# A change to a kernel

A Trainium2 kernel in raw Bass. Each change is traced through the code before it is run; then its result is given, and at the end why.

## The inputs

From the reference program:

~~~python
kernel_name = 'mk_conv_seq_d2_conv_nhwc768_r4_d220d0'
~~~

The reference program's inputs, by name, type and shape:

~~~text
x: float32 [4, 16, 16, 192]
L0_conv_ln1_g: float32 [192]
L0_conv_ln1_b: float32 [192]
L0_conv_qkv_w: float32 [192, 576]
L0_conv_qkv_b: float32 [576]
L0_conv_proj_w: float32 [192, 192]
L0_conv_proj_b: float32 [192]
L0_conv_rel_pos_h: float32 [27, 16]
L0_conv_rel_pos_w: float32 [27, 16]
L0_conv_ln2_g: float32 [192]
L0_conv_ln2_b: float32 [192]
L0_conv_fc1_w: float32 [192, 768]
L0_conv_fc1_b: float32 [768]
L0_conv_fc2_w: float32 [768, 192]
L0_conv_fc2_b: float32 [192]
L1_conv_w1: float32 [2, 8, 24, 24]
L1_conv_b1: float32 [2, 8, 24]
L1_conv_w2: float32 [2, 8, 24, 24]
L1_conv_b2: float32 [2, 8, 24]
~~~

## The kernel

This version passes the check below. Parts that the changes do not touch are left out, as marked.

~~~python
from contextlib import ExitStack
import concourse.bass as bass
from concourse import mybir
import numpy as np
F32 = mybir.dt.float32
F32R = mybir.dt.float32r
ALU = mybir.AluOpType
ACT = mybir.ActivationFunctionType
AX = mybir.AxisListType
B, H, W, C = 4, 16, 16, 192
NH, HD, WS = 12, 16, 14
MLP = 768
EPS = 1e-6
CF = C // 2
NT = B * H * W // 128
HH = NH // 2
WIN = WS * WS
HWIN = WIN // 2
GC = B * WIN
QB, QR, QN = GC, GC + 128, GC + 256
PADB = (WS - 2) * WS
PADR = WS * (WS - 2) + (WS - 2) * 2
KB, KPB = GC, GC + 112
KR = KPB + PADB
KPR = KR + 128
KN = KPR + PADR
BIG = 1e30
NB = 8
BS = C // NB
SHRINK = 0.01
NW = 9
CAS = C + 2
# ... lines 33 to 39 left out
    def key(col, kh, kw):
        for part in range(2):
            k[64 + 2 * kh + part, col] = 1
            k[96 + 2 * kw + part, col] = 1
# ... lines 44 to 116 left out
def bank_order():
    count, place = [0] * 8, {}
    def add(key, bank):
        place[key] = (bank, count[bank])
        count[bank] += 1
    turn = [0]
    def rotate(keys):
        for key in keys:
            add(key, turn[0] % 8)
            turn[0] += 1
# ... lines 127 to 135 left out
            add(("S", h, u), u % 2)
            add(("E", h, u), 2 + u % 2)
        add(("pvg", h), 4 + h % 2)
        if h % 2 == 0:
            add(("pvw", h // 2), 6)
        add(("mx", h), 7)
    turn[0] = 0
    rotate([("eT", u, n) for u in range(2) for n in range(3)] + [("wT", n) for n in range(2)])
    rotate([("oT", f, bp) for bp in range(3) for f in range(2)])
    rotate([("pr", n) for n in range(4)])
    rotate([("mT", bp, f) for bp in range(2) for f in range(2)])
    rotate(["w2T", "w2p", "b2w"])
    rotate([("f1", n, m) for n in range(2) for m in range(6)])
    rotate([("f2", n) for n in range(4)])
    rotate([("fa", n, f) for n in range(4) for f in range(2)])
    rotate([("fb", n) for n in range(4)])
    rotate([("fc", f, p) for f in range(2) for p in range(2)])
    rotate([("m1", f, x, p) for f in range(2) for x in range(2) for p in range(2)])
    rotate([("m2", n) for n in range(3)])
# ... lines 155 to 158 left out
def build(nc, a):
    place = bank_order()
    ctx = ExitStack()
    with ctx:
        def sb(name, shape, dt=F32):
            return ctx.enter_context(nc.sbuf_tensor(name, shape, dt))
        def sem(name):
            return ctx.enter_context(nc.semaphore(name))
        bank = [ctx.enter_context(nc.psum_tensor(f"bank{i}", [128, 512], F32)) for i in range(8)]
        bank_full = [sem(f"bank_full{i}") for i in range(8)]
        bank_free = [sem(f"bank_free{i}") for i in range(8)]
        def ps(key):
            return bank[place[key][0]]
        def filled(key):
            return bank_full[place[key][0]]
        def emptied(key):
            return bank_free[place[key][0]]
        def is_full(key):
            return bank_full[place[key][0]], place[key][1] + 1
        def is_read(key):
            return bank_free[place[key][0]], place[key][1] + 1
        def is_free(key):
            return bank_free[place[key][0]], place[key][1]
        ident = sb("ident", [128, 128])
# ... lines 183 to 202 left out
        half4 = sb("half4", [CF, NB // 2])
        w12 = sb("w12", [CF, 2, 2, 2, BS])
        b1c = sb("b1c", [CF, 2, 2])
        b20c = sb("b20c", [CF, 2])
        b2r = sb("b2r", [128, 2, C])
        NOP = 4
        AHEAD = 2
# ... lines 210 to 213 left out
        def raw(t):
            return t.bitcast(F32)
        ARENA = 34200
        arena = sb("arena", [128, ARENA])
        with ExitStack() as scores:
            qop = scores.enter_context(nc.sbuf_tensor("qop", [128, NOP, QN], F32R))
            kop = scores.enter_context(nc.sbuf_tensor("kop", [128, NOP, KN], F32R))
# ... lines 221 to 236 left out
        (relc, q2, k2, relw, qf, h1t, vaug, ev, evw) = layout(
            (84, (2, 2, 2, QN), F32R),
            (CF, (2, 2, QN), F32R),
            (CF, (2, 2, KN), F32R),
            (CF, (2, WS, 84), F32),
            (CF, (2, 1024), F32),
# ... lines 243 to 257 left out
        (on, onw, rden, rdenw, ot, x1, x1b, x1n, h2t, gl, y) = layout(
            (HWIN, (2, B, C), F32),
            (128, (2, C), F32),
            (HWIN, (2, NH, B), F32),
            (128, (NH, 2), F32),
            (CF, (2, 1024), F32),
# ... lines 264 to 272 left out
        wsum, wbd, w2t, wps, wab, bsum, bs = layout(
            (CF, (2, 2, 2, BS), F32),
            (CF, (2, 2, 2, CF), F32),
            (CF, (2, 2, CF), F32),
            (CF, (2, CF), F32),
            (CF, (2, 2, CF), F32),
# ... lines 279 to 282 left out
        def over(at, rows, a, b):
            return later[0:rows, at:at + a * b].rearrange("p (a b) -> p a b", a=a)
# ... lines 285 to 304 left out
        late_in = sem("late_in")
# ... lines 306 to 328 left out
        rden_done = sem("rden_done")
        x1n_done = sem("x1n_done")
# ... lines 331 to 333 left out
        wsum_done = sem("wsum_done")
        wbd_done = sem("wbd_done")
        wps_done = sem("wps_done")
        bsum_done = sem("bsum_done")
# ... lines 338 to 346 left out
        GROUPS = [(0, 2 * WIN), (2 * WIN, 4 * WIN), (GC, QN)]
        def win(t, piece, b0, nb):
            if piece == "G":
                return t[:, b0 * WIN:(b0 + nb) * WIN].rearrange("p (b h w) -> p b h w", b=nb, h=WS)
            if piece == "B":
                return t[:, QB + b0 * 28:QB + (b0 + nb) * 28].rearrange("p (b h w) -> p b h w", b=nb, h=2)
            return t[:, QR + b0 * 32:QR + (b0 + nb) * 32].rearrange("p (b h w) -> p b h w", b=nb, h=H)
        def nat(t, piece, nb):
            v = t.rearrange("p (b h w) -> p b h w", b=nb, h=H)
            return {"G": v[:, :, 0:WS, 0:WS], "B": v[:, :, WS:H, 0:WS], "R": v[:, :, :, WS:W]}[piece]
# ... lines 357 to 388 left out
            def load_maxima(h):
                sp.wait_ge(*is_read(("mx", h)))
                sp.dma_start(raw(qop[126:128, h % NOP, 0:GC]), raw(maxg[:, h % 2])).then_inc(max_loaded[h % 2], 16)
                sp.dma_start(raw(qop[126:128, h % NOP, QB:QN]), raw(maxw[:, h % 2])).then_inc(max_loaded[h % 2], 16)
# ... lines 393 to 434 left out
        def _(pool):
# ... lines 436 to 448 left out
            def halves(row):
                return row.rearrange("n o -> (n o)").rearrange("(f p) -> p f", p=CF)
            for dst, src in (
# ... lines 452 to 465 left out
                    (w12[:, 1, 1], a["w2"][1].rearrange("(f n) i o -> (n i) f o", f=2))):
                pool.dma_start(dst, src, allow_slow_non_contiguous=True).then_inc(late_in, 16)
            for f in range(2):
                pool.wait_ge(*is_read(("k", f, 2)))
                for at, n in ((KPB + 16, PADB - 16), (KPR, PADR)):
                    nc.gpsimd.tensor_copy(k2[:, f, :, at:at + n],
                                          k2[:, f, :, KPB:KPB + 1].to_broadcast([CF, 2, n])).then_inc(k_padded, 1)
                for j in range(HH):
                    h = f * HH + j
                    o = h % NOP
                    if h == 0:
                        pool.wait_ge(rows_copied, 16 * 2 * (NOP - 1))
                    if h >= NOP:
                        pool.wait_ge(*is_full(("E", h - NOP, 4)))
                        pool.wait_ge(*is_full(("E", h - NOP, 5)))
                    for axis in range(2):
                        for p in range(2):
                            pool.wait_ge(*is_read(("rel", f, axis, p)))
                        pool.dma_start(raw(qop[64 + 32 * axis:92 + 32 * axis, o]),
                                       raw(relc[WS * j:WS * (j + 1), f, axis])).then_inc(r_loaded[o], 16)
            pool.wait_ge(late_in, 15 * 16)
            for t in range(NT):
                nc.gpsimd.tensor_tensor(xt[:, t], xt[:, t], pb[:], ALU.add).then_inc(xpb_done, 1)
            for i in range(2):
                pool.wait_ge(veps_done, 3 + i)
                nc.gpsimd.tensor_tensor(rstd[:, 1, 4 * i:4 * i + 4], veps[:, 1, 4 * i:4 * i + 4],
                                        mhalf[:, 0:4], ALU.pow).then_inc(rstd_done, 1)
            for n in range(4):
                pool.wait_ge(*is_read(("pr", n)))
                for t in (2 * n, 2 * n + 1):
                    nc.gpsimd.tensor_tensor(x1b[:, t], x1[:, t], f2b[:], ALU.add).then_inc(x1b_done, 1)
        def normalised(eng, key, f, bp, into):
            eng.wait_ge(*is_full(key))
            for piece in "GBR":
                ins = into(win(h1t[:, f], piece, 2 * bp, 2), nat(ps(key)[0:CF, :], piece, 2))
            ins.then_inc(emptied(key), 1)
        def outputs_read(eng, copy, f, bp):
            key = ("oT", f, bp)
            eng.wait_ge(*is_full(key))
            if bp < 2:
                ins = copy(nat(ot[:, f, 512 * bp:512 * bp + 512], "G", 2),
                           ps(key)[0:CF, 0:2 * WIN].rearrange("p (b h w) -> p b h w", b=2, h=WS))
            else:
                copy(nat(ot[:, f], "B", B), ps(key)[0:CF, 0:112].rearrange("p (b h w) -> p b h w", b=B, h=2))
                ins = copy(nat(ot[:, f], "R", B),
                           ps(key)[0:CF, 128:256].rearrange("p (b h w) -> p b h w", b=B, h=H))
            ins.then_inc(emptied(key), 1)
        def fa_read(eng, copy, n, f):
            key = ("fa", n, f)
            eng.wait_ge(*is_full(key))
            src = ps(key)[0:CF, 0:400].rearrange("p (t m) -> p t m", t=2)
            dst = ya[:, f].rearrange("p (m g) -> p m g", m=16)[:, :, 16 * n:16 * n + 16]
            copy(dst.rearrange("p m (t h) -> p t m h", t=2),
                 src[:, :, 0:128].rearrange("p t (m h) -> p t m h", m=16))
            dst = an[:, f].rearrange("p (v g) -> p v g", v=NW)[:, :, 16 * n:16 * n + 16]
            copy(dst.rearrange("p v (t h) -> p t v h", t=2),
                 src[:, :, 128:200].rearrange("p t (v h) -> p t v h", v=NW)).then_inc(emptied(key), 1)
        def ia_read(eng, copy, n, f):
            key = ("ia", f, n)
            eng.wait_ge(*is_full(key))
            dst = iv[:, f].rearrange("p (m g) -> p m g", m=16)
            if n < 2:
                copy(dst[:, :, 28 * n:28 * n + 28].rearrange("p m (t g) -> p t m g", t=2),
                     ps(key)[0:CF, 0:448].rearrange("p (t m g) -> p t m g", t=2, m=16)).then_inc(emptied(key), 1)
            else:
                copy(dst[:, :, 56:64],
                     ps(key)[0:CF, 0:128].rearrange("p (m g) -> p m g", m=16)).then_inc(emptied(key), 1)
        def pair(key):
            return ps(key)[:, 0:2 * CAS].rearrange("p (j c) -> p j c", j=2)
        def k_places(key, f, g, part):
            c0, c1 = GROUPS[g]
            src = ps(key)[0:CF, 0:c1 - c0]
            if g < 2:
                return k2[:, f, part, c0:c1], src
            dst = k2[:, f, part, KB:KB + 2 * (KR - KB)].rearrange("p (g c) -> p g c", g=2)[:, :, 0:128]
            return dst, src.rearrange("p (g c) -> p g c", g=2)
        @block.scalar
        def _(act):
# ... lines 544 to 589 left out
            for n in range(NH + 3):
                m = n - 2
                for u in range(6):
                    if u == 1 and 1 <= n <= NH:
                        h = n - 1
                        key = ("mx", h)
                        act.wait_ge(*is_full(key))
                        if h >= 2:
                            act.wait_ge(max_loaded[h % 2], 32 * (h // 2))
                        nc.scalar.copy(maxg[:, h % 2], ps(key)[0:16, 0:HWIN])
                        nc.scalar.copy(maxw[:, h % 2], ps(key)[0:4, 128:256]).then_inc(emptied(key), 1)
                    if 0 <= m < NH:
                        key = ("E", m, u)
                        act.wait_ge(*is_full(key))
                        src = ps(key)
                        if u < 4:
                            if m >= 1:
                                act.wait_ge(*is_full(("pvg", m - 1)))
                            nc.scalar.activation(pg[:, u], src[0:HWIN, 0:2 * WIN], ACT.Exp).then_inc(emptied(key), 1)
                        else:
                            if m >= 2:
                                act.wait_ge(*is_full(("pvw", m // 2 - 1)))
                            dst, r0, r1 = (pwb, 112, 84) if u == 4 else (pwr, 128, 96)
                            nc.scalar.activation(dst[0:r0, m % 2, 0:128], src[0:r0, 0:128], ACT.Exp)
                            nc.scalar.activation(dst[0:r1, m % 2, 128:384], src[0:r1, 128:384],
                                                 ACT.Exp).then_inc(emptied(key), 1)
                    if u == 1 and 0 <= m - 1 < NH:
                        key = ("pvg", m - 1)
                        act.wait_ge(*is_full(key))
                        nc.scalar.copy(ev[:, m - 1], ps(key)[:, 0:WIN]).then_inc(emptied(key), 1)
            for bp in range(3):
                outputs_read(act, nc.scalar.copy, 0, bp)
            act.wait_ge(late_in, 15 * 16)
            for bp in range(2):
                key = ("mT", bp, 0)
                act.wait_ge(*is_full(key))
                nc.scalar.activation(h2t[:, 0, 512 * bp:512 * bp + 512], ps(key)[0:CF, :], ACT.Identity,
                                     scale=ln2[:, 0, 0:1], bias=ln2[:, 0, 1:2]).then_inc(emptied(key), 1)
            for n in range(2):
                for m in range(6):
                    key = ("f1", n, m)
                    act.wait_ge(*is_full(key))
                    nc.scalar.activation(gl[:, m, 512 * n:512 * n + 512], ps(key)[:, :], ACT.Gelu,
                                         bias=f1b[:, m:m + 1]).then_inc(emptied(key), 1)
            for n in range(4):
                fa_read(act, nc.scalar.copy, n, 0)
            for n in range(4):
                key = ("fb", n)
                act.wait_ge(*is_full(key))
                nc.scalar.copy(fbp[:, 2 * n:2 * n + 2], pair(key)[:, :, 0:C]).then_inc(fb_kept, 1)
            for f in range(2):
                for x in range(2):
                    for p in range(2):
                        key = ("m1", f, x, p)
                        act.wait_ge(*is_full(key))
                        c0, c1 = ((0, 252), (252, 576))[p]
                        nc.scalar.activation(o1[:, x, f, c0:c1], ps(key)[0:CF, 0:c1 - c0], ACT.Relu,
# ... lines 647 to 649 left out
            for n in (0, 2):
                key = ("ib", n)
                act.wait_ge(*is_full(key))
                nc.scalar.copy(ibq[:, 2 * n:2 * n + 2], pair(key)).then_inc(emptied(key), 1)
        @block.vector
        def _(dve):
            def norm_stats(ln, i, src):
                for t in range(4 * i, 4 * i + 4):
                    ins = nc.vector.bn_stats(stats[:, ln, t], src[:, t])
                ins.then_inc(stats_done, 1)
                dve.wait_ge(stats_done, 2 * ln + i + 1)
                for t in range(4 * i, 4 * i + 4):
                    ins = nc.vector.bn_aggr(mv[:, ln, t], stats[:, ln, t])
                ins.then_inc(mean_done, 1)
                dve.wait_ge(mean_done, 2 * ln + i + 1)
                nc.vector.tensor_scalar(veps[:, ln, 4 * i:4 * i + 4], mv[:, ln, 4 * i:4 * i + 4, 1], EPS, None,
                                        ALU.add).then_inc(veps_done, 1)
# ... lines 667 to 696 left out
            for f in range(2):
                for g, (c0, c1) in enumerate(GROUPS):
                    key = ("q", f, g)
                    dve.wait_ge(q_high, 3 * f + g + 1)
                    nc.vector.scalar_tensor_tensor(q2[:, f, 1, c0:c1], ps(key)[0:CF, 0:c1 - c0], bqkv[:, f:f + 1],
                                                   q2[:, f, 0, c0:c1].bitcast(F32), ALU.add,
                                                   ALU.subtract).then_inc(emptied(key), 1)
                for g in range(3):
                    key = ("k", f, g)
# ... lines 706 to 708 left out
                    nc.vector.scalar_tensor_tensor(dst, src, bk4[:, f:f + 1], high.bitcast(F32), ALU.add,
                                                   ALU.subtract).then_inc(emptied(key), 1)
                for axis in range(2):
                    for p in range(2):
# ... lines 713 to 722 left out
            for n in range(6):
# ... lines 724 to 726 left out
                t = 2 * n if n < 4 else 4 + n
                nc.vector.tensor_tensor(
                    vaug[0:rows, t:t + tiles, :, 0:HD],
                    ps(key)[0:rows, 0:tiles * C].rearrange("p (t h d) -> p t h d", t=tiles, h=NH),
                    bv[0:rows, None].to_broadcast([rows, tiles, C]).rearrange("p t (h d) -> p t h d", h=NH),
                    ALU.add).then_inc(emptied(key), 1)
            dve.wait_ge(set_up, 5)
            for n in range(NH + 3):
                for u in range(6):
                    if n < NH:
                        key = ("S", n, u)
                        dve.wait_ge(*is_full(key))
                        if u == 0 and n >= 2:
# ... lines 740 to 744 left out
                                                AX.X, ALU.max, negate=True).then_inc(emptied(key), 1)
                    if u == 1 and 4 <= n <= NH + 2 and n % 2 == 0:
                        i = (n - 4) // 2
                        key = ("pvw", i)
                        dve.wait_ge(*is_full(key))
                        nc.vector.tensor_copy(evw[:, i], ps(key)[:, 0:128]).then_inc(emptied(key), 1)
                if n < NH:
                    dve.wait_ge(*is_read(("S", n, 4)))
                    dve.wait_ge(*is_read(("S", n, 5)))
                    if n >= 2:
                        dve.wait_ge(*is_full(("mx", n - 2)))
                    whole, parts = negmax[:, n % 2], negmax2[:, n % 2]
                    nc.vector.tensor_copy(parts[:, 0:8].bitcast(F32R), whole[:, 0:8])
                    nc.vector.tensor_copy(parts[:, 16:18].bitcast(F32R), whole[:, 8:10]).then_inc(max_high, 1)
                    dve.wait_ge(max_high, n + 1)
                    nc.vector.tensor_tensor(parts[:, 8:16], whole[:, 0:8], parts[:, 0:8], ALU.subtract)
                    nc.vector.tensor_tensor(parts[:, 18:20], whole[:, 8:10], parts[:, 16:18],
                                            ALU.subtract).then_inc(max_split, 1)
            recips = 0
            for u in range(2):
                for n in range(3):
                    key = ("eT", u, n)
                    dve.wait_ge(*is_full(key))
                    src = ps(key)[0:HWIN, :].rearrange("p (h b d) -> p h b d", h=4, b=B)
                    rd = rden[:, u, 4 * n:4 * n + 4]
                    nc.vector.reciprocal(rd, src[:, :, :, HD]).then_inc(rden_done, 1)
                    recips += 1
                    dve.wait_ge(rden_done, recips)
                    nc.vector.tensor_tensor(
                        on[:, u].rearrange("p b (h d) -> p h b d", h=NH)[:, 4 * n:4 * n + 4], src[:, :, :, 0:HD],
                        rd[:, :, :, None].to_broadcast([HWIN, 4, B, HD]), ALU.mult).then_inc(emptied(key), 1)
            for n, hs in enumerate((8, 4)):
                key = ("wT", n)
                dve.wait_ge(*is_full(key))
                src = ps(key)[:, 0:64 * hs].rearrange("p (h g d) -> p h g d", h=hs, g=2)
                rd = rdenw[:, 8 * n:8 * n + hs]
                nc.vector.reciprocal(rd, src[:, :, :, HD]).then_inc(rden_done, 1)
                recips += 1
                dve.wait_ge(rden_done, recips)
                ins = nc.vector.tensor_tensor(
                    onw.rearrange("p g (h d) -> p h g d", h=NH)[:, 8 * n:8 * n + hs], src[:, :, :, 0:HD],
                    rd[:, :, :, None].to_broadcast([128, hs, 2, HD]), ALU.mult)
                ins.then_inc(emptied(key), 1)
            for bp in range(3):
                outputs_read(dve, nc.vector.tensor_copy, 1, bp)
            dve.wait_ge(xpb_done, NT)
            for n in range(4):
                key = ("pr", n)
                dve.wait_ge(*is_full(key))
                nc.vector.tensor_tensor(x1[:, 2 * n:2 * n + 2], ps(key)[:, 0:2 * C].rearrange("p (t c) -> p t c", t=2),
                                        xt[:, 2 * n:2 * n + 2], ALU.add).then_inc(emptied(key), 1)
                if n % 2:
                    dve.wait_ge(*is_read(("pr", n - 1)))
                    dve.wait_ge(*is_read(("pr", n)))
                    norm_stats(1, n // 2, x1)
            for i in range(2):
                dve.wait_ge(rstd_done, 3 + i)
                for t in range(4 * i, 4 * i + 4):
                    ins = nc.vector.tensor_scalar(x1n[:, t], x1[:, t], mv[:, 1, t, 0:1], rstd[:, 1, t:t + 1],
                                                  ALU.subtract, ALU.mult)
                ins.then_inc(x1n_done, 1)
            dve.wait_ge(late_in, 15 * 16)
            for bp in range(2):
                key = ("mT", bp, 1)
                dve.wait_ge(*is_full(key))
                nc.vector.tensor_scalar(h2t[:, 1, 512 * bp:512 * bp + 512], ps(key)[0:CF, :], ln2[:, 1, 0:1],
                                        ln2[:, 1, 1:2], ALU.mult, ALU.add).then_inc(emptied(key), 1)
            for i in range(2):
                nc.vector.tensor_tensor(wsum[:, i, 0], w12[:, i, 0], w12[:, i, 1], ALU.add).then_inc(wsum_done, 1)
                nc.vector.tensor_tensor(wsum[:, i, 1], w12[:, i, 0], w12[:, i, 1], ALU.subtract).then_inc(wsum_done, 1)
            dve.wait_ge(wsum_done, 4)
            for i in range(2):
                for x in range(2):
                    nc.vector.tensor_tensor(
                        wbd[:, i, x].rearrange("p f (n o) -> p f n o", n=NB // 2),
                        wsum[:, i, x, :, None].to_broadcast([CF, 2, NB // 2, BS]),
                        half4[:, None, :, None].to_broadcast([CF, 2, NB // 2, BS]), ALU.mult).then_inc(wbd_done, 1)
            dve.wait_ge(wbd_done, 4)
            nc.vector.tensor_tensor(wps[:], wbd[:, 1, 0], wbd[:, 1, 1], ALU.add).then_inc(wps_done, 1)
            nc.vector.tensor_tensor(bsum, b2r[:, 0], b2r[:, 1], ALU.add).then_inc(bsum_done, 1)
            dve.wait_ge(*is_full("w2T"))
            nc.vector.tensor_copy(w2t.rearrange("p x f c -> p (x f c)"), ps("w2T")[0:CF, 0:4 * CF]).then_inc(emptied("w2T"), 1)
            dve.wait_ge(*is_full("w2p"))
            dve.wait_ge(wps_done, 1)
            nc.vector.tensor_tensor(wab[:, 0], ps("w2p")[0:CF, 0:2 * CF].rearrange("p (f c) -> p f c", f=2),
                                    wbd[:, 1, 0], ALU.add)
            nc.vector.tensor_tensor(wab[:, 1], ps("w2p")[0:CF, 2 * CF:4 * CF].rearrange("p (f c) -> p f c", f=2),
                                    wps[:], ALU.add).then_inc(emptied("w2p"), 1)
            dve.wait_ge(*is_full("b2w"))
            dve.wait_ge(bsum_done, 1)
            nc.vector.tensor_tensor(bs, ps("b2w")[:, 0:C], bsum, ALU.add).then_inc(emptied("b2w"), 1)
            dve.wait_ge(x1b_done, NT)
            for n in range(4):
                key = ("f2", n)
                dve.wait_ge(*is_full(key))
                nc.vector.tensor_tensor(y[:, 2 * n:2 * n + 2], ps(key)[:, 0:2 * C].rearrange("p (t c) -> p t c", t=2),
                                        x1b[:, 2 * n:2 * n + 2], ALU.add).then_inc(emptied(key), 1)
            for n in range(4):
                fa_read(dve, nc.vector.tensor_copy, n, 1)
# ... lines 844 to 852 left out
            for n in range(3):
# ... lines 854 to 857 left out
                nc.vector.tensor_tensor(sm[0:rows, t], ps(key)[0:rows, 0:tiles * C].rearrange("p (t c) -> p t c", t=tiles),
                                        bs[0:rows, None].to_broadcast([rows, tiles, C]), ALU.add).then_inc(emptied(key), 1)
                dve.wait_ge(*is_read(key))
                nc.vector.tensor_scalar(sc[0:rows, t], sm[0:rows, t], -SHRINK, SHRINK, ALU.max,
                                        ALU.min).then_inc(clipped, 1)
                dve.wait_ge(clipped, n + 1)
                nc.vector.tensor_tensor(ss[0:rows, t], sm[0:rows, t], sc[0:rows, t], ALU.subtract).then_inc(shrunk, 1)
            for n in range(3):
                ia_read(dve, nc.vector.tensor_copy, n, 1)
# ... lines 867 to 879 left out
        def _(pe):
# ... lines 881 to 972 left out
            def values_g(h, c):
                key = ("pvg", h)
                if c == 0:
                    pe.wait_ge(*is_free(key))
                    pe.wait_ge(*is_read(("E", h, 2)))
                    pe.wait_ge(*is_read(("E", h, 3)))
                for b in range(B):
                    ins = mm(ps(key)[32 * b:32 * b + 32, 0:WIN], vaug[0:HWIN, 2 * b + c, h],
                             pg[:, b, WIN * c:WIN * c + WIN], start=c == 0, stop=c == 1)
                if c == 1:
                    ins.then_inc(filled(key), 1)
            def values_w(i):
                key = ("pvw", i)
                pe.wait_ge(*is_free(key))
                pe.wait_ge(*is_read(("E", 2 * i + 1, 4)))
                pe.wait_ge(*is_read(("E", 2 * i + 1, 5)))
                for c in range(3):
                    for e in range(2):
                        for g, (src, own, pad) in enumerate(((pwb, 112, 84), (pwr, 128, 96))):
                            rows, tile = (own, 8 + g) if c == 0 else (pad, 10)
                            q0 = 32 * (2 * e + g)
                            ins = mm(ps(key)[q0:q0 + 32, 0:128], vaug[0:rows, tile, 2 * i + e],
                                     src[0:rows, e, 128 * c:128 * c + 128], start=c == 0, stop=c == 2)
                ins.then_inc(filled(key), 1)
            def max_rows(h):
                key = ("mx", h)
                pe.wait_ge(*is_free(key))
                pe.wait_ge(max_split, h + 1)
                nc.tensor.transpose(ps(key)[0:16, 0:HWIN], negmax2[0:HWIN, h % 2, 0:16], ident[0:HWIN, 0:HWIN])
                nc.tensor.transpose(ps(key)[0:4, 128:256], negmax2[:, h % 2, 16:20], ident[:]).then_inc(filled(key), 1)
            pe.wait_ge(*is_read(("v", 5)))
            pe.wait_ge(v_padded, 1)
            pe.wait_ge(set_up, 6)
            pe.wait_ge(rows_set, 2)
            pe.wait_ge(rows_copied, 16 * 2 * (NOP - 1))
            for n in range(NH + 3):
                m = n - 2
# ... lines 1010 to 1018 left out
                    if u == 0 and second and m >= 1:
                        values_g(m - 1, 1)
                    if u == 1 and m >= 2 and m % 2 == 0:
                        values_w(m // 2 - 1)
                    if u == 5 and second:
                        values_g(m, 0)
                if m == NH - 1:
                    values_g(m, 1)
            for u in range(2):
                for n in range(3):
                    key = ("eT", u, n)
                    pe.wait_ge(*is_free(key))
                    pe.wait_ge(*is_read(("pvg", 4 * n + 3)))
                    for i in range(4):
                        ins = nc.tensor.transpose(ps(key)[0:HWIN, 128 * i:128 * i + 128],
                                                  ev[:, 4 * n + i, HWIN * u:HWIN * u + HWIN], ident[:])
                    ins.then_inc(filled(key), 1)
            for n, hp in enumerate((range(0, 4), range(4, 6))):
                key = ("wT", n)
                pe.wait_ge(*is_free(key))
                pe.wait_ge(*is_read(("pvw", hp[-1])))
                for i, p in enumerate(hp):
                    ins = nc.tensor.transpose(ps(key)[:, 128 * i:128 * i + 128], evw[:, p], ident[:])
                ins.then_inc(filled(key), 1)
            for bp in range(3):
                for f in range(2):
                    key = ("oT", f, bp)
                    pe.wait_ge(*is_free(key))
                    for k in [("eT", u, n) for u in range(2) for n in range(3)] if bp < 2 else [("wT", 0), ("wT", 1)]:
                        pe.wait_ge(*is_read(k))
                    for i in range(4 if bp < 2 else 2):
                        if bp < 2:
                            b, u = 2 * bp + i // 2, i % 2
                            ins = nc.tensor.transpose(ps(key)[0:CF, HWIN * i:HWIN * i + HWIN],
                                                      on[:, u, b, CF * f:CF * f + CF], ident[0:HWIN, 0:HWIN])
                        else:
                            ins = nc.tensor.transpose(ps(key)[0:CF, 128 * i:128 * i + 128],
                                                      onw[:, i, CF * f:CF * f + CF], ident[:])
                    ins.then_inc(filled(key), 1)
            pe.wait_ge(late_in, 15 * 16)
            pe.wait_ge(weights_in, 48)
            for bp in range(3):
                for f in range(2):
                    pe.wait_ge(*is_read(("oT", f, bp)))
            for n in range(4):
                key = ("pr", n)
                pe.wait_ge(*is_free(key))
                for t in range(2):
                    for c in range(2):
                        ins = mm(ps(key)[:, C * t:C * t + C], ot[:, c, 128 * (2 * n + t):128 * (2 * n + t) + 128],
                                 wproj[:, c], start=c == 0, stop=c == 1)
                ins.then_inc(filled(key), 1)
            for bp in range(2):
                pe.wait_ge(x1n_done, bp + 1)
                for f in range(2):
                    key = ("mT", bp, f)
                    pe.wait_ge(*is_free(key))
                    for t in range(4):
                        ins = nc.tensor.transpose(ps(key)[0:CF, 128 * t:128 * t + 128],
                                                  x1n[:, 4 * bp + t, CF * f:CF * f + CF], ident[:])
                    ins.then_inc(filled(key), 1)
            pe.wait_ge(wbd_done, 4)
            pe.wait_ge(*is_free("w2T"))
            for i in range(4):
                ins = nc.tensor.transpose(ps("w2T")[0:CF, CF * i:CF * i + CF], wbd[:, 1, i // 2, i % 2],
                                          ident[0:CF, 0:CF])
            ins.then_inc(filled("w2T"), 1)
            pe.wait_ge(*is_free("w2p"))
            pe.wait_ge(*is_read("w2T"))
            for i in range(4):
                ins = mm(ps("w2p")[0:CF, CF * i:CF * i + CF], w2t[:, i // 2, i % 2], wbd[:, 1, 1, i % 2],
                         start=True, stop=True)
            ins.then_inc(filled("w2p"), 1)
            pe.wait_ge(*is_free("b2w"))
            for f in range(2):
                ins = mm(ps("b2w")[:, CF * f:CF * f + CF], b20c[:, f:f + 1].to_broadcast([CF, 128]), wbd[:, 1, 1, f],
                         start=True, stop=True)
            ins.then_inc(filled("b2w"), 1)
            for n in range(2):
                for f in range(2):
                    pe.wait_ge(*is_read(("mT", n, f)))
                for m in range(6):
                    key = ("f1", n, m)
                    pe.wait_ge(*is_free(key))
                    for c in range(2):
                        ins = mm(ps(key)[:, :], wf1[:, c, 128 * m:128 * m + 128], h2t[:, c, 512 * n:512 * n + 512],
                                 start=c == 0, stop=c == 1)
                    ins.then_inc(filled(key), 1)
            for n in range(4):
                key = ("f2", n)
                pe.wait_ge(*is_free(key))
                for m in range(6):
                    pe.wait_ge(*is_read(("f1", n // 2, m)))
                for t in range(2):
                    for m in range(6):
                        ins = mm(ps(key)[:, C * t:C * t + C], gl[:, m, 128 * (2 * n + t):128 * (2 * n + t) + 128],
                                 wf2[:, m], start=m == 0, stop=m == 5)
                ins.then_inc(filled(key), 1)
            pe.wait_ge(tables_in, 6 * 16)
            for n in range(4):
                pe.wait_ge(*is_read(("f2", n)))
                for f in range(2):
                    key = ("fa", n, f)
                    pe.wait_ge(*is_free(key))
                    for t in range(2):
                        ins = mm(ps(key)[0:CF, 200 * t:200 * t + 200], y[:, 2 * n + t, CF * f:CF * f + CF], fw,
                                 start=True, stop=True)
                    ins.then_inc(filled(key), 1)
            for n in range(4):
                for f in range(2):
                    pe.wait_ge(*is_read(("fa", n, f)))
            for n in range(4):
                key = ("fb", n)
                pe.wait_ge(*is_free(key))
                for t in range(2):
                    for f in range(2):
# ... lines 1135 to 1159 left out
                        def tiles(t):
                            return t[:, :, 28 * p:28 * p + 28].rearrange("p v (t g) -> p t v g", t=2)
# ... lines 1162 to 1219 left out
_INS = {"x": "x", "L0_conv_ln1_g": "ln1_g", "L0_conv_ln1_b": "ln1_b", "L0_conv_qkv_w": "qkv_w",
# ... lines 1221 to 1224 left out
def kernel(**inputs):
# ... lines 1226 to 1230 left out
    for name, v in {**given, **tables()}.items():
        arrays[f"in_{name}"] = v
        aps[name] = nc.dram_tensor(f"in_{name}", v.shape, mybir.dt.from_np(v.dtype), kind="ExternalInput").ap()
    aps["scratch"] = nc.dram_tensor("scratch", (B, H, W, C), F32, kind="Internal").ap()
    aps["out"] = nc.dram_tensor("out_dram", (B, H, W, C), F32, kind="ExternalOutput").ap()
# ... lines 1236 to 1239 left out
~~~

## The check

Each version is built for the chip and then run in the instruction-level simulator with its race detector on. The run must end, and the outputs must be finite and agree with the reference within bounds. A version can fail by a data race, a semaphore race, a deadlock, NaN or inf, wrong values, a read of memory that it has not written, or a refusal by the build. The simulator fills memory that was never written with NaN and refuses most reads of bytes that still belong to an earlier tile.

## Change 1, to the kernel above

~~~diff
--- before.py
+++ after.py
@@ -139,13 +139,19 @@
         if h % 2 == 0:
             add(("pvw", h // 2), 6)
         add(("mx", h), 7)
-    turn[0] = 0
-    rotate([("eT", u, n) for u in range(2) for n in range(3)] + [("wT", n) for n in range(2)])
-    rotate([("oT", f, bp) for bp in range(3) for f in range(2)])
+    for n in range(2):
+        for u in range(2):
+            add(("eT", u, n), u)
+    add(("wT", 0), 0)
+    turn[0] = 1
+    rotate([("wT", 1), ("eT", 0, 2), ("eT", 1, 2)])
+    rotate([("oT", f, bp) for bp in (2, 0, 1) for f in range(2)])
     rotate([("pr", n) for n in range(4)])
-    rotate([("mT", bp, f) for bp in range(2) for f in range(2)])
     rotate(["w2T", "w2p", "b2w"])
-    rotate([("f1", n, m) for n in range(2) for m in range(6)])
+    rotate([("mT", 0, f) for f in range(2)])
+    rotate([("f1", 0, m) for m in range(4)])
+    rotate([("mT", 1, f) for f in range(2)])
+    rotate([("f1", 0, m) for m in range(4, 6)] + [("f1", 1, m) for m in range(6)])
     rotate([("f2", n) for n in range(4)])
     rotate([("fa", n, f) for n in range(4) for f in range(2)])
     rotate([("fb", n) for n in range(4)])
@@ -487,6 +493,19 @@
             for t in range(NT):
                 nc.gpsimd.tensor_tensor(xt[:, t], xt[:, t], pb[:], ALU.add).then_inc(xpb_done, 1)
             for i in range(2):
+                nc.gpsimd.tensor_tensor(wsum[:, i, 0], w12[:, i, 0], w12[:, i, 1], ALU.add).then_inc(wsum_done, 1)
+                nc.gpsimd.tensor_tensor(wsum[:, i, 1], w12[:, i, 0], w12[:, i, 1], ALU.subtract).then_inc(wsum_done, 1)
+            pool.wait_ge(wsum_done, 4)
+            for i in range(2):
+                for x in range(2):
+                    nc.gpsimd.tensor_tensor(
+                        wbd[:, i, x].rearrange("p f (n o) -> p f n o", n=NB // 2),
+                        wsum[:, i, x, :, None].to_broadcast([CF, 2, NB // 2, BS]),
+                        half4[:, None, :, None].to_broadcast([CF, 2, NB // 2, BS]), ALU.mult).then_inc(wbd_done, 1)
+            pool.wait_ge(wbd_done, 4)
+            nc.gpsimd.tensor_tensor(wps[:], wbd[:, 1, 0], wbd[:, 1, 1], ALU.add).then_inc(wps_done, 1)
+            nc.gpsimd.tensor_tensor(bsum, b2r[:, 0], b2r[:, 1], ALU.add).then_inc(bsum_done, 1)
+            for i in range(2):
                 pool.wait_ge(veps_done, 3 + i)
                 nc.gpsimd.tensor_tensor(rstd[:, 1, 4 * i:4 * i + 4], veps[:, 1, 4 * i:4 * i + 4],
                                         mhalf[:, 0:4], ALU.pow).then_inc(rstd_done, 1)
@@ -617,16 +636,21 @@
                         key = ("pvg", m - 1)
                         act.wait_ge(*is_full(key))
                         nc.scalar.copy(ev[:, m - 1], ps(key)[:, 0:WIN]).then_inc(emptied(key), 1)
-            for bp in range(3):
+            for bp in (2, 0, 1):
                 outputs_read(act, nc.scalar.copy, 0, bp)
+            act.wait_ge(*is_full("w2T"))
+            nc.scalar.copy(w2t.rearrange("p x f c -> p (x f c)"), ps("w2T")[0:CF, 0:4 * CF]).then_inc(emptied("w2T"), 1)
             act.wait_ge(late_in, 15 * 16)
-            for bp in range(2):
+            def shifted_0(bp):
                 key = ("mT", bp, 0)
                 act.wait_ge(*is_full(key))
                 nc.scalar.activation(h2t[:, 0, 512 * bp:512 * bp + 512], ps(key)[0:CF, :], ACT.Identity,
                                      scale=ln2[:, 0, 0:1], bias=ln2[:, 0, 1:2]).then_inc(emptied(key), 1)
+            shifted_0(0)
             for n in range(2):
                 for m in range(6):
+                    if (n, m) == (0, 4):
+                        shifted_0(1)
                     key = ("f1", n, m)
                     act.wait_ge(*is_full(key))
                     nc.scalar.activation(gl[:, m, 512 * n:512 * n + 512], ps(key)[:, :], ACT.Gelu,
@@ -730,6 +754,24 @@
                     ps(key)[0:rows, 0:tiles * C].rearrange("p (t h d) -> p t h d", t=tiles, h=NH),
                     bv[0:rows, None].to_broadcast([rows, tiles, C]).rearrange("p t (h d) -> p t h d", h=NH),
                     ALU.add).then_inc(emptied(key), 1)
+            recips = [0]
+            def over_sums(key, src, rd, dst):
+                dve.wait_ge(*is_full(key))
+                nc.vector.reciprocal(rd, src[:, :, :, HD]).then_inc(rden_done, 1)
+                recips[0] += 1
+                dve.wait_ge(rden_done, recips[0])
+                nc.vector.tensor_tensor(dst, src[:, :, :, 0:HD], rd[:, :, :, None].to_broadcast(list(dst.shape)),
+                                        ALU.mult).then_inc(emptied(key), 1)
+            def tokens_g(u, n):
+                key = ("eT", u, n)
+                over_sums(key, ps(key)[0:HWIN, :].rearrange("p (h b d) -> p h b d", h=4, b=B),
+                          rden[:, u, 4 * n:4 * n + 4],
+                          on[:, u].rearrange("p b (h d) -> p h b d", h=NH)[:, 4 * n:4 * n + 4])
+            def tokens_w(n):
+                key, hs = ("wT", n), (8, 4)[n]
+                over_sums(key, ps(key)[:, 0:64 * hs].rearrange("p (h g d) -> p h g d", h=hs, g=2),
+                          rdenw[:, 8 * n:8 * n + hs],
+                          onw.rearrange("p g (h d) -> p h g d", h=NH)[:, 8 * n:8 * n + hs])
             dve.wait_ge(set_up, 5)
             for n in range(NH + 3):
                 for u in range(6):
@@ -748,6 +790,10 @@
                         key = ("pvw", i)
                         dve.wait_ge(*is_full(key))
                         nc.vector.tensor_copy(evw[:, i], ps(key)[:, 0:128]).then_inc(emptied(key), 1)
+                    if n in (NH, NH + 1) and u in (2, 4):
+                        tokens_g(u // 2 - 1, n - NH)
+                    if n == NH + 1 and u == 5:
+                        tokens_w(0)
                 if n < NH:
                     dve.wait_ge(*is_read(("S", n, 4)))
                     dve.wait_ge(*is_read(("S", n, 5)))
@@ -760,70 +806,43 @@
                     nc.vector.tensor_tensor(parts[:, 8:16], whole[:, 0:8], parts[:, 0:8], ALU.subtract)
                     nc.vector.tensor_tensor(parts[:, 18:20], whole[:, 8:10], parts[:, 16:18],
                                             ALU.subtract).then_inc(max_split, 1)
-            recips = 0
+            tokens_w(1)
             for u in range(2):
-                for n in range(3):
-                    key = ("eT", u, n)
-                    dve.wait_ge(*is_full(key))
-                    src = ps(key)[0:HWIN, :].rearrange("p (h b d) -> p h b d", h=4, b=B)
-                    rd = rden[:, u, 4 * n:4 * n + 4]
-                    nc.vector.reciprocal(rd, src[:, :, :, HD]).then_inc(rden_done, 1)
-                    recips += 1
-                    dve.wait_ge(rden_done, recips)
-                    nc.vector.tensor_tensor(
-                        on[:, u].rearrange("p b (h d) -> p h b d", h=NH)[:, 4 * n:4 * n + 4], src[:, :, :, 0:HD],
-                        rd[:, :, :, None].to_broadcast([HWIN, 4, B, HD]), ALU.mult).then_inc(emptied(key), 1)
-            for n, hs in enumerate((8, 4)):
-                key = ("wT", n)
-                dve.wait_ge(*is_full(key))
-                src = ps(key)[:, 0:64 * hs].rearrange("p (h g d) -> p h g d", h=hs, g=2)
-                rd = rdenw[:, 8 * n:8 * n + hs]
-                nc.vector.reciprocal(rd, src[:, :, :, HD]).then_inc(rden_done, 1)
-                recips += 1
-                dve.wait_ge(rden_done, recips)
-                ins = nc.vector.tensor_tensor(
-                    onw.rearrange("p g (h d) -> p h g d", h=NH)[:, 8 * n:8 * n + hs], src[:, :, :, 0:HD],
-                    rd[:, :, :, None].to_broadcast([128, hs, 2, HD]), ALU.mult)
-                ins.then_inc(emptied(key), 1)
-            for bp in range(3):
+                tokens_g(u, 2)
+            for bp in (2, 0, 1):
                 outputs_read(dve, nc.vector.tensor_copy, 1, bp)
             dve.wait_ge(xpb_done, NT)
-            for n in range(4):
+            def residual(n):
                 key = ("pr", n)
                 dve.wait_ge(*is_full(key))
                 nc.vector.tensor_tensor(x1[:, 2 * n:2 * n + 2], ps(key)[:, 0:2 * C].rearrange("p (t c) -> p t c", t=2),
                                         xt[:, 2 * n:2 * n + 2], ALU.add).then_inc(emptied(key), 1)
-                if n % 2:
-                    dve.wait_ge(*is_read(("pr", n - 1)))
-                    dve.wait_ge(*is_read(("pr", n)))
-                    norm_stats(1, n // 2, x1)
-            for i in range(2):
+            def x1_normalised(i):
                 dve.wait_ge(rstd_done, 3 + i)
                 for t in range(4 * i, 4 * i + 4):
                     ins = nc.vector.tensor_scalar(x1n[:, t], x1[:, t], mv[:, 1, t, 0:1], rstd[:, 1, t:t + 1],
                                                   ALU.subtract, ALU.mult)
                 ins.then_inc(x1n_done, 1)
-            dve.wait_ge(late_in, 15 * 16)
-            for bp in range(2):
+            def shifted_1(bp):
                 key = ("mT", bp, 1)
                 dve.wait_ge(*is_full(key))
                 nc.vector.tensor_scalar(h2t[:, 1, 512 * bp:512 * bp + 512], ps(key)[0:CF, :], ln2[:, 1, 0:1],
                                         ln2[:, 1, 1:2], ALU.mult, ALU.add).then_inc(emptied(key), 1)
-            for i in range(2):
-                nc.vector.tensor_tensor(wsum[:, i, 0], w12[:, i, 0], w12[:, i, 1], ALU.add).then_inc(wsum_done, 1)
-                nc.vector.tensor_tensor(wsum[:, i, 1], w12[:, i, 0], w12[:, i, 1], ALU.subtract).then_inc(wsum_done, 1)
-            dve.wait_ge(wsum_done, 4)
-            for i in range(2):
-                for x in range(2):
-                    nc.vector.tensor_tensor(
-                        wbd[:, i, x].rearrange("p f (n o) -> p f n o", n=NB // 2),
-                        wsum[:, i, x, :, None].to_broadcast([CF, 2, NB // 2, BS]),
-                        half4[:, None, :, None].to_broadcast([CF, 2, NB // 2, BS]), ALU.mult).then_inc(wbd_done, 1)
-            dve.wait_ge(wbd_done, 4)
-            nc.vector.tensor_tensor(wps[:], wbd[:, 1, 0], wbd[:, 1, 1], ALU.add).then_inc(wps_done, 1)
-            nc.vector.tensor_tensor(bsum, b2r[:, 0], b2r[:, 1], ALU.add).then_inc(bsum_done, 1)
-            dve.wait_ge(*is_full("w2T"))
-            nc.vector.tensor_copy(w2t.rearrange("p x f c -> p (x f c)"), ps("w2T")[0:CF, 0:4 * CF]).then_inc(emptied("w2T"), 1)
+            residual(0)
+            residual(1)
+            dve.wait_ge(*is_read(("pr", 0)))
+            dve.wait_ge(*is_read(("pr", 1)))
+            norm_stats(1, 0, x1)
+            residual(2)
+            x1_normalised(0)
+            residual(3)
+            dve.wait_ge(*is_read(("pr", 2)))
+            dve.wait_ge(*is_read(("pr", 3)))
+            norm_stats(1, 1, x1)
+            dve.wait_ge(late_in, 15 * 16)
+            shifted_1(0)
+            x1_normalised(1)
+            shifted_1(1)
             dve.wait_ge(*is_full("w2p"))
             dve.wait_ge(wps_done, 1)
             nc.vector.tensor_tensor(wab[:, 0], ps("w2p")[0:CF, 0:2 * CF].rearrange("p (f c) -> p f c", f=2),
@@ -1000,6 +1019,21 @@
                 pe.wait_ge(max_split, h + 1)
                 nc.tensor.transpose(ps(key)[0:16, 0:HWIN], negmax2[0:HWIN, h % 2, 0:16], ident[0:HWIN, 0:HWIN])
                 nc.tensor.transpose(ps(key)[0:4, 128:256], negmax2[:, h % 2, 16:20], ident[:]).then_inc(filled(key), 1)
+            def tokens_g(u, n):
+                key = ("eT", u, n)
+                pe.wait_ge(*is_free(key))
+                pe.wait_ge(*is_read(("pvg", 4 * n + 3)))
+                for i in range(4):
+                    ins = nc.tensor.transpose(ps(key)[0:HWIN, 128 * i:128 * i + 128],
+                                              ev[:, 4 * n + i, HWIN * u:HWIN * u + HWIN], ident[:])
+                ins.then_inc(filled(key), 1)
+            def tokens_w(n):
+                key, pairs = ("wT", n), (range(0, 4), range(4, 6))[n]
+                pe.wait_ge(*is_free(key))
+                pe.wait_ge(*is_read(("pvw", pairs[-1])))
+                for i, p in enumerate(pairs):
+                    ins = nc.tensor.transpose(ps(key)[:, 128 * i:128 * i + 128], evw[:, p], ident[:])
+                ins.then_inc(filled(key), 1)
             pe.wait_ge(*is_read(("v", 5)))
             pe.wait_ge(v_padded, 1)
             pe.wait_ge(set_up, 6)
@@ -1022,29 +1056,20 @@
                         values_w(m // 2 - 1)
                     if u == 5 and second:
                         values_g(m, 0)
+                    if n in (NH, NH + 1) and u in (2, 4):
+                        tokens_g(u // 2 - 1, n - NH)
+                    if n == NH + 1 and u == 5:
+                        tokens_w(0)
                 if m == NH - 1:
                     values_g(m, 1)
+            tokens_w(1)
             for u in range(2):
-                for n in range(3):
-                    key = ("eT", u, n)
-                    pe.wait_ge(*is_free(key))
-                    pe.wait_ge(*is_read(("pvg", 4 * n + 3)))
-                    for i in range(4):
-                        ins = nc.tensor.transpose(ps(key)[0:HWIN, 128 * i:128 * i + 128],
-                                                  ev[:, 4 * n + i, HWIN * u:HWIN * u + HWIN], ident[:])
-                    ins.then_inc(filled(key), 1)
-            for n, hp in enumerate((range(0, 4), range(4, 6))):
-                key = ("wT", n)
-                pe.wait_ge(*is_free(key))
-                pe.wait_ge(*is_read(("pvw", hp[-1])))
-                for i, p in enumerate(hp):
-                    ins = nc.tensor.transpose(ps(key)[:, 128 * i:128 * i + 128], evw[:, p], ident[:])
-                ins.then_inc(filled(key), 1)
-            for bp in range(3):
+                tokens_g(u, 2)
+            for bp in (2, 0, 1):
                 for f in range(2):
                     key = ("oT", f, bp)
                     pe.wait_ge(*is_free(key))
-                    for k in [("eT", u, n) for u in range(2) for n in range(3)] if bp < 2 else [("wT", 0), ("wT", 1)]:
+                    for k in (("eT", 0, 2), ("eT", 1, 2)) if bp < 2 else (("wT", 0), ("wT", 1)):
                         pe.wait_ge(*is_read(k))
                     for i in range(4 if bp < 2 else 2):
                         if bp < 2:
@@ -1057,26 +1082,17 @@
                     ins.then_inc(filled(key), 1)
             pe.wait_ge(late_in, 15 * 16)
             pe.wait_ge(weights_in, 48)
-            for bp in range(3):
-                for f in range(2):
-                    pe.wait_ge(*is_read(("oT", f, bp)))
             for n in range(4):
                 key = ("pr", n)
                 pe.wait_ge(*is_free(key))
+                for f in range(2):
+                    pe.wait_ge(*is_read(("oT", f, 2)))
+                    pe.wait_ge(*is_read(("oT", f, n // 2)))
                 for t in range(2):
                     for c in range(2):
                         ins = mm(ps(key)[:, C * t:C * t + C], ot[:, c, 128 * (2 * n + t):128 * (2 * n + t) + 128],
                                  wproj[:, c], start=c == 0, stop=c == 1)
                 ins.then_inc(filled(key), 1)
-            for bp in range(2):
-                pe.wait_ge(x1n_done, bp + 1)
-                for f in range(2):
-                    key = ("mT", bp, f)
-                    pe.wait_ge(*is_free(key))
-                    for t in range(4):
-                        ins = nc.tensor.transpose(ps(key)[0:CF, 128 * t:128 * t + 128],
-                                                  x1n[:, 4 * bp + t, CF * f:CF * f + CF], ident[:])
-                    ins.then_inc(filled(key), 1)
             pe.wait_ge(wbd_done, 4)
             pe.wait_ge(*is_free("w2T"))
             for i in range(4):
@@ -1094,16 +1110,30 @@
                 ins = mm(ps("b2w")[:, CF * f:CF * f + CF], b20c[:, f:f + 1].to_broadcast([CF, 128]), wbd[:, 1, 1, f],
                          start=True, stop=True)
             ins.then_inc(filled("b2w"), 1)
-            for n in range(2):
+            def normalised_t(bp):
+                pe.wait_ge(x1n_done, bp + 1)
+                for f in range(2):
+                    key = ("mT", bp, f)
+                    pe.wait_ge(*is_free(key))
+                    for t in range(4):
+                        ins = nc.tensor.transpose(ps(key)[0:CF, 128 * t:128 * t + 128],
+                                                  x1n[:, 4 * bp + t, CF * f:CF * f + CF], ident[:])
+                    ins.then_inc(filled(key), 1)
+            def hidden(n, ms):
                 for f in range(2):
                     pe.wait_ge(*is_read(("mT", n, f)))
-                for m in range(6):
+                for m in ms:
                     key = ("f1", n, m)
                     pe.wait_ge(*is_free(key))
                     for c in range(2):
                         ins = mm(ps(key)[:, :], wf1[:, c, 128 * m:128 * m + 128], h2t[:, c, 512 * n:512 * n + 512],
                                  start=c == 0, stop=c == 1)
                     ins.then_inc(filled(key), 1)
+            normalised_t(0)
+            hidden(0, range(0, 4))
+            normalised_t(1)
+            hidden(0, range(4, 6))
+            hidden(1, range(0, 6))
             for n in range(4):
                 key = ("f2", n)
                 pe.wait_ge(*is_free(key))
~~~

### Trace

1. The diff in order.
 - `bank_order`: new PSUM banks and counts for eT, wT, oT, pr, w2T/w2p/b2w, mT and f1.
 - Pool: gains the `wsum`, `wbd`, `wps`, `bsum` arithmetic after `xpb_done`.
 - Scalar: `outputs_read` order becomes (2, 0, 1); it gains the w2T read; mT(·,0) reads are split around f1(0,4).
 - Vector: `over_sums`, `tokens_g`, `tokens_w` run partly inside the head loop; residual, norm and shift steps are interleaved; the `wsum`..`bsum` block and the w2t copy are removed.
 - Tensor: the same tokens functions; oT and pr waits narrowed; mT moved after b2w and interleaved with f1.

2. New banks, by hand. eT(0,0), eT(0,1) and wT0 are on bank 0; eT(1,0) and eT(1,1) are on bank 1. Then `turn[0] = 1`:
 - wT1 on 1, eT(0,2) on 2, eT(1,2) on 3; turn is 4.
 - oT in order (0,2), (1,2), (0,0), (1,0), (0,1), (1,1): banks 4, 5, 6, 7, 0, 1; turn is 10.
 - pr 0..3: banks 2, 3, 4, 5; turn is 14.
 - w2T on 6, w2p on 7, b2w on 0; turn is 17.
 - mT(0,0) on 1, mT(0,1) on 2; turn is 19.
 - f1(0,0..3): banks 3, 4, 5, 6; turn is 23.
 - mT(1,0) on 7, mT(1,1) on 0; turn is 25.
 - f1(0,4) on 1, f1(0,5) on 2, f1(1,0..5) on 3, 4, 5, 6, 7, 0.

3. Does Tensor's issue order match the counts on each bank? In its loop n=12 gives eT(0,0) and eT(1,0) at u=2 and 4; n=13 gives eT(0,1), eT(1,1), then wT0 at u=5. After the loop come wT1, eT(0,2), eT(1,2), the oT keys, pr, w2T, w2p, b2w, mT(0), f1(0,0..3), mT(1), and the rest. That is the order of the `add` calls, so the fill counts agree. S for the last head is on banks 0 and 1 and is issued at n=11 or earlier as far as the vector loop (`if n < NH`) shows; the tensor lines 1010-1018 are left out.

4. Are early eT transposes fed in time? eT(u,0) needs pvg(3) read; eT(u,1) at n=13 needs `is_read(("pvg", 7))`, which Scalar performs at n=10 (`m - 1` = 7). wT0 needs pvw(3), copied by Vector at n=10. Vector reads eT at the same (n, u) as Tensor fills it. No cycle arises here. wT1 needs pvw(5), filled at n=14 u=1 and copied by Vector at n=14 u=1, before its own `tokens_w(1)`. Consistent.

5. Does the narrowed wait in oT lose a dependency? For bp<2 it waits only for eT(0,2) and eT(1,2). Vector emits the other eT multiplies before these in its queue, and the Trainium skill calls that queue strict FIFO. Banks 2 and 3 are emptied by the later multiplies. Also oT(0,1) and oT(1,1) wait on banks 0 and 1, which cover the earlier eT readers; oT(f,0) has no such wait of its own. The skill says an instruction starts after the pipe empties unless it is not held, so whether the earlier writes are visible through the last one's semaphore is not settled outright, but in-order completion on one engine makes it likely. This remains a minor doubt.

6. pr waits: for n it waits oT(f,2) and oT(f, n//2). Block n=0 covers tokens 0..255, batch 0; n=2 starts batch 2. For bp<2, oT bp holds window tokens of batches 2bp and 2bp+1, which go into 512 columns of `ot`; oT(f,2) holds the other tokens of all batches. The ranges match.

7. Pool arithmetic. It reads `w12`, `half4` and `b2r`, and `late_in` at 15*16 has been awaited above. The operands are SBUF, legal for Pool, and semaphore waits separate `wsum`, `wbd` and `wps`. Are `wsum`, `wbd`, `wps`, `bsum` bytes shared with live attention tiles or with `on`? They come from `layout(...)`, whose body and start are left out, so aliasing cannot be decided. `rstd` by Pool still follows `veps_done`; Pool's new work needs nothing from Vector's late steps, so no cycle arises there.

8. w2T: Tensor fills bank 6 after `wbd_done` 4; Scalar reads it right after its oT reads. Scalar's wait needs Tensor to pass pr, whose banks 2..5 had eT(0,2), eT(1,2), oT(0,2), oT(1,2), all emptied by Vector or Scalar before. Then w2p (bank 7) needs oT(1,0) read and w2T read. Both occur. w2p is filled, and b2w (bank 0) is filled after oT(0,1) is read. Progress continues.

9. Tensor next runs `normalised_t(0)`: x1n_done 1, mT(0,0) on bank 1 after oT(1,1), mT(0,1) on bank 2 after pr 0. Vector has done `residual(0)` and emits x1n for half 0. Full is reached. Vector passes `shifted_1(0)`; Scalar passes `shifted_0(0)`. `hidden(0, range(0, 4))` uses banks 3..6, last held by pr 1, pr 2, pr 3 and w2T, all emptied (`residual(3)` precedes `shifted_1(0)`). Scalar reads those four.

10. Tensor then runs `normalised_t(1)`. It waits `x1n_done` 2, given by Vector's `x1_normalised(1)`. Then for f=0 it runs `pe.wait_ge(*is_free(key))` with key ("mT",1,0) on bank 7. The previous user of bank 7 is w2p, so the threshold counts w2p's `emptied("w2p")` increment. Who makes it? Only Vector, in the unmoved lines `dve.wait_ge(*is_full("w2p"))` through `.then_inc(emptied("w2p"), 1)`.

11. Where are those in Vector's queue? The new text ends `shifted_1(0)`, `x1_normalised(1)`, `shifted_1(1)`, and only then comes the w2p wait. `shifted_1(1)` begins with `dve.wait_ge(*is_full(("mT", 1, 1)))`, on bank 0. Tensor fills mT(1,1) only after mT(1,0), and bank 0 itself needs b2w emptied, which Vector does after w2p. So Tensor waits on Vector's w2p read, and Vector waits on Tensor's mT(1,1).

12. Could another increment release bank 7? `is_free` asks for exactly the number of earlier users on that bank, each emptied once: the mx copies, oT(1,0), w2p. No printed line empties bank 7 an extra time, and the next user's increment lies after the fill. Before the change mT preceded w2T in the rotation and in Tensor's order, so no such loop existed. Scalar then stalls in `shifted_0(1)`. No engine can release another.

13. Ranking. The cycle in steps 10 and 11 is certain on every schedule and rests wholly on printed lines. The possible overlay of `wsum` and its neighbours by Pool cannot be settled, and the oT doubt is slight. The forecast is a deadlock at mT(1,0), with Vector held in `shifted_1(1)`.

Verdict before the run: it deadlocks (chance of passing: 3 in 100).

### Result

The version deadlocked.

~~~text
DeadlockException: Deadlock detected!
simulate(): machine quiescent with 34 timeline(s) still parked — deadlock:
  core 0 I-1393: parked on SemWait { wait: SyncWait { sync_type: semaphore, id: 100, ant_name: Some("bank_full0"), wait_mode: sem_ge_imm, wait_value: Some(46), wait_reg: None }, receive_overhead_ns: 7 }
  core 0 I-2565: parked on SemWait { wait: SyncWait { sync_type: semaphore, id: 115, ant_name: Some("bank_free7"), wait_mode: sem_ge_imm, wait_value: Some(18), wait_reg: None }, receive_overhead_ns: 29 }
  core 0 I-259: parked on SemWait { wait: SyncWait { sync_type: semaphore, id: 109, ant_name: Some("bank_free1"), wait_mode: sem_ge_imm, wait_value: Some(47), wait_reg: None }, receive_overhead_ns: 0 }
[cut]
~~~

## Trying a fix

Steps 10 and 11 found this cycle. bank_full0 at 46 is Vector's wait for mT(1,1) in `shifted_1(1)`; bank_free7 at 18 is Tensor's for mT(1,0), short of w2p's read. Vector must read w2p and b2w first. The message is cut after its third wait.

~~~diff
--- before.py
+++ after.py
@@ -843,5 +843,4 @@
             shifted_1(0)
             x1_normalised(1)
-            shifted_1(1)
             dve.wait_ge(*is_full("w2p"))
             dve.wait_ge(wps_done, 1)
@@ -853,4 +852,5 @@
             dve.wait_ge(bsum_done, 1)
             nc.vector.tensor_tensor(bs, ps("b2w")[:, 0:C], bsum, ALU.add).then_inc(emptied("b2w"), 1)
+            shifted_1(1)
             dve.wait_ge(x1b_done, NT)
             for n in range(4):
~~~

Tensor fills w2p and b2w before `normalised_t(0)`, so Vector can empty banks 7 and 0 without mT(1,·). Tensor then fills both mT(1) keys and `shifted_1(1)` follows. Bank assignments and counts stay the same, and `x1_normalised(1)` still comes earlier. The remaining risk is the left-out layout: `wab` and `bs` are now written before h2t's second half, and Pool's early weight writes could overlap live bytes. No race was reported before the stall, so a pass is likely. Chance of passing: 85 in 100.

The patched version passed the check.

The run confirms that the cycle is gone and that values and memory checks hold in the simulator; the patched version was not run on a chip. The patch cures the fault by moving one read. It gives up only the early place of `shifted_1(1)`, which now waits behind the w2p and b2w reads. The cause ties 46 and 18 to their keys flatly, but both counts rest on left-out keys, so that match is likely.

## Why change 1 failed

The rule comes from the code: each queue executes its waits in order, so a bank's last reader has to stand before any wait in its own queue that needs the bank's next fill. Before the change, Tensor filled both mT(1) keys ahead of w2T, w2p and b2w, so Vector's mT reads needed none of those banks.

A chip would hang too (not run); the Trainium skill's page "Debugging Trainium Hangs" names unsatisfiable semaphore waits as a cause.

The trace in hindsight. The forecast of a deadlock was right. Steps 10 and 11 decided it, from printed lines.

Step 12 is incomplete in "the mx copies, oT(1,0), w2p" as the full list of earlier users: these are 14, and the threshold in the message is 4 higher, so likely 4 earlier keys in left-out lines also use bank 7. The conclusion stands.

Step 5 leaves a doubt, in "is not settled outright", that printed lines settle without the last multiply's semaphore. Tensor's `is_free` wait for wT0 covers eT(0,0) and eT(0,1), and the one for wT1 covers eT(1,0) and eT(1,1). Both come before any oT.

Step 7 rested on left-out `layout` lines; step 3 partly on left-out Tensor lines. The patched version keeps the Pool block and passed, so the doubt of step 7 closes in the simulator only; step 5's narrowed wait is kept as well.

To carry over. When PSUM keys are re-rotated onto banks and reads are interleaved anew, list for each new fill the bank's previous user, and check that its reader sits before any wait in the reader's own queue on that fill, or on a later fill that the filling queue makes. Where the reader and the wait are in different queues, follow the waits through each queue and look for a cycle.
